# A change to a kernel

A Trainium2 kernel in raw Bass. Each change is traced through the code before it is run; then its result is given, and at the end why.

## The inputs

The reference program's inputs, by name, type and shape:

~~~text
x: float32 [16, 256, 256]
ctx_1024: float32 [16, 77, 256]
L0_attn_w_qkv: float32 [768, 256]
L0_attn_w_out: float32 [256, 256]
L0_attn_b_out: float32 [256]
L0_xattn_Wq: float32 [256, 256]
L0_xattn_bq: float32 [256]
L0_xattn_Wk: float32 [256, 256]
L0_xattn_bk: float32 [256]
L0_xattn_Wv: float32 [256, 256]
L0_xattn_bv: float32 [256]
L0_ffn_ln1_weight: float32 [256]
L0_ffn_ln1_bias: float32 [256]
L0_ffn_ln2_weight: float32 [256]
L0_ffn_ln2_bias: float32 [256]
L0_ffn_qkv_weight: float32 [384, 256]
L0_ffn_proj_weight: float32 [256, 256]
L0_ffn_router_weight: float32 [8, 256]
L0_ffn_moe_w1: float32 [8, 256, 512]
L0_ffn_moe_w2: float32 [8, 512, 256]
~~~

## The kernel

This version passes the check below. Parts that the changes do not touch are left out, as marked.

~~~python
from contextlib import ExitStack
import numpy as np
import concourse.bass as bass
from concourse import mybir
F32 = mybir.dt.float32
F32R = mybir.dt.float32r
BF16 = mybir.dt.bfloat16
I32 = mybir.dt.int32
U32 = mybir.dt.uint32
ALU = mybir.AluOpType
ACT = mybir.ActivationFunctionType
AX = mybir.AxisListType.X
P = 128
B, N, D = 16, 256, 256
TOKENS = B * N
C = D // P
T = N // P
HD = 16
CTX = 77
H, KV = 16, 4
REP = H // KV
# ... lines 22 to 27 left out
BLK = P // B
# ... lines 29 to 33 left out
LOW = -1e38
BIG = 3.4028234663852886e38
class Steps:
    def __init__(self, eng, sem):
        self.eng, self.sem, self.base, self.n = eng, sem, 0, 0
    def mark(self, ins):
        ins.then_inc(self.sem, 1)
        self.n += 1
        return self.base + self.n
    def need(self, value):
        self.eng.wait_ge(self.sem, value)
    def need_apart(self, value):
        wait_apart(self.eng, self.sem, value)
    def chain(self, ins):
        self.need(self.mark(ins))
    def repeat(self, count, per):
        entry = self.base + self.n
        with self.eng.Fori(0, count) as j:
            self.base, self.n = j * per + entry, 0
            yield j
            assert self.n == per, f"{self.n} steps a turn"
        self.base, self.n = entry + count * per, 0
def wait(eng, sem, value):
    if not isinstance(value, int) or value > 0:
        eng.wait_ge(sem, value)
def wait_apart(eng, sem, value):
    eng.wait_ge(sem, value)
    eng.nop(nofuse=True)
def bcast(ap, shape):
    return ap.to_broadcast(shape)
class Batch:
# ... lines 65 to 69 left out
    def there(self):
        return not isinstance(self.n, int) or 0 <= self.n < B
def upto(n):
    return min(n, B) if isinstance(n, int) else n
class Memory:
    def __init__(self, nc, stack, prefix):
        self.nc, self.stack, self.prefix = nc, stack, prefix
    def sb(self, name, shape, dt=F32):
        return self.stack.enter_context(self.nc.sbuf_tensor(f"{self.prefix}_{name}", shape, dt))
    def ps(self, name, shape):
        return self.stack.enter_context(self.nc.psum_tensor(f"{self.prefix}_{name}", shape, F32))
    def sem(self, name):
        return self.stack.enter_context(self.nc.semaphore(f"{self.prefix}_{name}"))
def split_products(nc, out, pairs, start=True, stop=True):
    for i, ((a_hi, a_lo), (b_hi, b_lo)) in enumerate(pairs):
        nc.tensor.matmul(out, a_hi, b_hi, start=(start and i == 0), stop=False)
        nc.tensor.matmul(out, a_hi, b_lo, start=False, stop=False)
        ins = nc.tensor.matmul(out, a_lo, b_hi, start=False, stop=(stop and i == len(pairs) - 1))
    return ins
def layer_norm_stats(steps, nc, rows, stats, mv, to_pool):
    k = rows.shape[1]
    for t in range(k):
        last = steps.mark(nc.vector.bn_stats(stats[:, t, :], rows[:, t, :]))
    steps.need_apart(last)
    for t in range(k):
        ins = nc.vector.bn_aggr(mv[:, t, :], stats[:, t, :])
        if t < k - 1:
            steps.mark(ins)
    ins.then_inc(to_pool, 1)
def context_keys(nc, mem_all, dram, const, kept):
# ... lines 100 to 178 stand in the diff
                        nc.vector.tensor_tensor(kept[name + "_lo"][:, cs, :], whole[name][:, cs, :],
                                                kept[name + "_hi"][:, cs, :].bitcast(F32), ALU.subtract).then_inc(weights_split, 1)
                dve.wait_ge(weights_split, C + 1)
# ... lines 182 to 204 stand in the diff
def two_attentions(nc, mem_all, dram, const, kept, keep):
    with ExitStack() as stack:
        m = Memory(nc, stack, "at")
        w_qkv_hi, w_out_hi, b_out, w_v, b_v = (kept[n] for n in ("w_qkv_hi", "w_out_hi", "b_out", "w_v", "b_v"))
        w_qkv_lo, w_out_lo = kept["w_qkv_lo"], kept["w_out_lo"]
        qk, k_bias, weights_in = kept["qk"], kept["k_bias"], kept["weights_in"]
        resid, x2_out = keep["resid"], keep["x2_out"]
        x_t = kept["x_t"]
        x_hi = [m.sb(f"x_hi{i}", [P, C, N], F32R) for i in range(2)]
        x_lo = [m.sb(f"x_lo{i}", [P, C, N], F32R) for i in range(2)]
        x_tok = [m.sb(f"x_tok{i}", [P, T, D]) for i in range(2)]
        e_q, r_q = m.sb("e_q", [P, C * N]), m.sb("r_q", [P, C * N])
        e_k, r_k = m.sb("e_k", [P, T, D]), m.sb("r_k", [P, T, D])
        q = [m.sb(f"q{i}", [P, C, N]) for i in range(2)]
        k = [m.sb(f"k{i}", [P, T, D]) for i in range(2)]
        v = [m.sb(f"v{i}", [P, T, C, P + 1]) for i in range(2)]
        kv_sum = m.sb("kv_sum", [P, C, P + P // HD])
# ... lines 222 to 244 left out
        p_sum = p_x1 = m.ps("p_sum_x1", [P, C, N])
        p_q = p_s = m.ps("p_q_s", [P, C, N])
        p_kv = [m.ps(f"p_kv{t}", [P, 2 * D]) for t in range(T)]
        p_num = [m.ps("p_num_v", [P, 2 * D]), m.ps("p_num_p", [P, 2 * D])]
        p_v, p_p = p_num
        p_out = p_att = m.ps("p_out_att", [P, 2, D])
        p_o = m.ps("p_o", [P, T, D])
        x_t_in = kept["x_t_in"]
        x_tok_in, ctx_in = ([m.sem(f"{n}{i}") for i in range(2)] for n in ("x_tok_in", "ctx_in"))
        s_ready, var_ready, var_done, rstd_ready = (
            [m.sem(f"{n}{i}") for i in range(2)] for n in ("s_ready", "var_ready", "var_done", "rstd_ready"))
        (ones_set, q_mm, kv_mm, sum_mm, num_mm, out_mm, q_exp, kv_act, att_mm, q_ready, k_ready, diag_ready, att_ready, att_high, att_split, x_high,
         x_split,
         bias_added, x1_ready, x1_bv_ready, x1_t_mm, s_mm, p_t_mm, v_mm, o_mm, x1_t_ready, sc_ready, exp_done,
         prob_t_ready, xv_ready, x2_ready, mean_scaled, shift_ready, own_var_step, x2_scale_ready, dve_step) = (m.sem(n) for n in (
             "ones_set", "q_mm", "kv_mm", "sum_mm", "num_mm", "out_mm", "q_exp", "kv_act", "att_mm", "q_ready", "k_ready",
             "diag_ready", "att_ready", "att_high", "att_split", "x_high", "x_split", "bias_added", "x1_ready", "x1_bv_ready", "x1_t_mm", "s_mm", "p_t_mm", "v_mm",
             "o_mm", "x1_t_ready", "sc_ready", "exp_done", "prob_t_ready", "xv_ready", "x2_ready", "mean_scaled", "shift_ready", "own_var_step", "x2_scale_ready", "dve_step"))
        def pipeline(step, repeat):
            for b in range(-1, 4):
                step(Batch(b // 2, b % 2))
            for j in repeat(B // 2 - 3):
                step(Batch(j + 2, 0))
                step(Batch(j + 2, 1))
            for b in range(B - 2, B + 3):
# ... lines 270 to 275 left out
        with nc.Block() as block:
            @block.sync
            def _(sp):
                def load_x_t(k):
                    wait(sp, x_split, k.n - 1)
                    sp.dma_start(x_t[k.par][:, :, :], dram["x_t"][:, :, bass.ds(k.n * N, N)]).then_inc(x_t_in[k.par], 16)
                def load_later_weights():
                    for name in ("ln1_w", "ln1_b", "ln2_w", "ln2_b"):
                        sp.dma_start(keep[name][:, :], dram[name]).then_inc(keep["weights_in"], 16)
                    for name in ("w_qkv2", "w_router"):
                        sp.dma_start(keep[name][:, :, :], dram[name]).then_inc(keep["weights_in"], 16)
                    for half in range(2):
                        sp.dma_start(keep["w_proj"][half * P // 2:(half + 1) * P // 2, :, :], dram["w_proj"])\
                          .then_inc(keep["weights_in"], 16)
                def load_experts(k):
                    sp.dma_start(keep["w1"][:, k.n:k.n + 1, :], dram["moe_w1_rows"][:, k.n:k.n + 1, :])\
                      .then_inc(keep["experts_in"], 16)
                    sp.dma_start(keep["w2"][:, 2 * k.n:2 * k.n + 2, :], dram["moe_w2_rows"][:, 2 * k.n:2 * k.n + 2, :])\
                      .then_inc(keep["experts_in"], 16)
                def load_rows(k):
                    if k.off(2).there:
                        load_x_t(k.off(2))
                    wait(sp, s_ready[0], k.n - 1)
                    sp.dma_start(x_tok[k.par][:, :, :], dram["x_rows"][:, bass.ds(k.n * T, T), :])\
                      .then_inc(x_tok_in[k.par], 16)
                def load_context(k):
                    wait(sp, v_mm, k.n - 1)
                    sp.dma_start(ctx_b[k.par][:, :, :], dram["ctx_t"][:, :, bass.ds(k.n * CTX, CTX)])\
                      .then_inc(ctx_in[k.par], 16)
                    load_experts(k)
                def place_rows(k):
                    sp.wait_ge(x2_ready, k.n + 1)
                    sp.wait_ge(x2_scale_ready, k.n + 1)
                    for t in range(T):
                        sp.dma_start(resid[bass.ds(k.n * BLK + t * (BLK // T), BLK // T), :, :], x2[k.par][:, t, :])\
                          .then_inc(x2_out[k.par], 16)
                for n in range(2):
                    load_rows(Batch(0, n))
                    load_context(Batch(0, n))
                load_later_weights()
                for n in range(2, B + 4):
                    if n < B:
                        load_rows(Batch(n // 2, n % 2))
                    if n >= 4:
                        place_rows(Batch((n - 4) // 2, n % 2))
                    if n < B:
                        load_context(Batch(n // 2, n % 2))
            @block.gpsimd
            def _(pool):
# ... lines 325 to 328 left out
                def root(which, turns):
                    wait_apart(pool, var_ready[which], turns)
                    nc.gpsimd.tensor_scalar(var[which][:, :], mv[which][:, :, 1], EPS, None, ALU.add).then_inc(var_done[which], 1)
                    pool.wait_ge(var_done[which], turns)
                    nc.gpsimd.tensor_tensor(rstd[which][:, :], var[which][:, :], const["minus_half"][:, 0:T], ALU.pow)\
# ... lines 334 to 338 left out
                def step(k):
                    ahead, nxt, pre, old = k.off(2), k.off(1), k.off(-1), k.off(-2)
                    if pre.there:
# ... lines 342 to 344 left out
                        nc.gpsimd.tensor_tensor(x1_bv[pre.par][:, :, :], x1[pre.par][:, :, :],
                                                bcast(b_v[:, :].unsqueeze(1), [P, T, D]), ALU.add).then_inc(x1_bv_ready, 1)
                    if nxt.there:
                        pool.wait_ge(x_tok_in[nxt.par], nxt.turn * 16 + 16)
                        nc.gpsimd.tensor_tensor(x_tok[nxt.par][:, :, :], x_tok[nxt.par][:, :, :],
                                                bcast(b_out[:, :].unsqueeze(1), [P, T, D]), ALU.add).then_inc(bias_added, 1)
                    if ahead.there:
                        x_low(ahead)
                    if old.there:
                        root(1, old.n + 1)
                        pool.wait_ge(rstd_ready[1], old.n + 1)
                        nc.gpsimd.tensor_tensor(scaled_mean[:, :], mv[1][:, :, 0], rstd[1][:, :], ALU.mult).then_inc(mean_scaled, 1)
                        nc.gpsimd.tensor_tensor(own_var[:, :], mv[1][:, :, 1], rstd[1][:, :], ALU.mult).then_inc(own_var_step, 1)
                        wait_apart(pool, mean_scaled, old.n + 1)
                        nc.gpsimd.tensor_scalar(shift[:, :], scaled_mean[:, :], -1.0, None, ALU.mult).then_inc(shift_ready, 1)
                        done = old.n * 3
                        pool.wait_ge(own_var_step, done + 1)
                        nc.gpsimd.tensor_tensor(own_var[:, :], own_var[:, :], rstd[1][:, :], ALU.mult).then_inc(own_var_step, 1)
                        wait_apart(pool, own_var_step, done + 2)
                        nc.gpsimd.tensor_scalar(own_var[:, :], own_var[:, :], EPS, None, ALU.add).then_inc(own_var_step, 1)
                        pool.wait_ge(own_var_step, done + 3)
                        wait(pool, x2_out[old.par], old.turn * T * 16)
                        nc.gpsimd.tensor_tensor(x2[old.par][:, :, D], own_var[:, :], const["minus_half"][:, 0:T], ALU.pow)\
# ... lines 368 to 371 left out
            def _(act):
# ... lines 373 to 377 left out
                def kv_features(k, t):
# ... lines 379 to 384 left out
                    nc.scalar.activation(v[k.par][:, t, :, 0:P], p_kv[t][:, D:2 * D].rearrange("p (c e) -> p c e", c=C),
                                         ACT.Copy).then_inc(kv_act, 1)
                def high_x(k):
                    act.wait_ge(x_t_in[k.par], k.turn * 16 + 16)
                    wait(act, kv_mm, (k.n - 1) * T)
                    nc.scalar.activation(x_hi[k.par][:, :, :], x_t[k.par][:, :, :], ACT.Copy).then_inc(x_high, 1)
                def high_att(k):
                    act.wait_ge(att_mm, k.n + 1)
                    wait(act, out_mm, k.n)
                    nc.scalar.activation(att_hi[:, :, :], p_att[:, :, :], ACT.Copy).then_inc(att_high, 1)
                def x1_t_copy(k):
                    act.wait_ge(x1_t_mm, k.n + 1)
                    wait(act, s_mm, k.n)
                    nc.scalar.activation(x1_t[:, :, :], p_x1[:, :, :], ACT.Copy).then_inc(x1_t_ready, 1)
# ... lines 399 to 404 left out
                def prob_t_copy(k):
                    act.wait_ge(p_t_mm, k.n + 1)
                    wait(act, o_mm, k.n)
                    nc.scalar.activation(prob_t[:, :, :], p_p[0:CTX, 0:T * P].rearrange("p (t n) -> p t n", t=T),
                                         ACT.Copy).then_inc(prob_t_ready, 1)
                def xv_copy(k):
                    act.wait_ge(v_mm, k.n + 1)
                    nc.scalar.activation(xv[:, :], p_v[0:CTX, 0:D], ACT.Copy).then_inc(xv_ready, 1)
                def normalise_and_store(k):
                    wait(act, x2_out[k.par], k.turn * T * 16)
                    act.wait_ge(shift_ready, k.n + 1)
                    for t in range(T):
                        ins = nc.scalar.activation(x2[k.par][:, t, 0:D], s[1][:, t, :], ACT.Identity,
                                                   bias=shift[:, t:t + 1], scale=rstd[1][:, t:t + 1])
# ... lines 419 to 443 left out
            def _(dve):
                steps = Steps(dve, dve_step)
                def q_combine(k):
                    dve.wait_ge(q_exp, k.n + 1)
                    wait(dve, num_mm, k.n - 1)
                    nc.vector.scalar_tensor_tensor(q[k.par][:, :, :].rearrange("p c n -> p (c n)"), e_q[:, :], 1.0, r_q[:, :],
                                                   ALU.min, ALU.add).then_inc(q_ready, 1)
                def k_combine(n):
                    dve.wait_ge(kv_act, n.n * T + T)
                    wait(dve, sum_mm, n.n - 1)
                    nc.vector.scalar_tensor_tensor(k[n.par][:, :, :], e_k[:, :, :], 1.0, r_k[:, :, :],
                                                   ALU.min, ALU.add).then_inc(k_ready, 1)
# ... lines 456 to 464 left out
                        ins = nc.vector.tensor_scalar(kv_sum[:, c, P:], const["head_mask"][:, :], p_sum[:, c, P:P + 1],
                                                      None, ALU.mult)
# ... lines 467 to 521 left out
                def scores(n):
# ... lines 523 to 528 left out
                    nc.vector.tensor_scalar(top[:, :], top[:, :], -1.0, None, ALU.mult).then_inc(sc_ready, 1)
# ... lines 530 to 553 left out
            def _(pe):
                def project_q(n):
# ... lines 556 to 558 left out
                    for o in range(C):
                        cols = slice(o * P, (o + 1) * P)
# ... lines 561 to 629 left out
                        ins = nc.tensor.transpose(p_p[0:CTX, t * P:(t + 1) * P], prob[:, t, :], const["identity"][:, :])
# ... lines 631 to 675 left out
class Banks:
    def __init__(self, m, name, banks, order):
        self.banks = banks
        self.full = [m.sem(f"{name}_full{i}") for i in range(len(banks))]
        self.free = [m.sem(f"{name}_free{i}") for i in range(len(banks))]
# ... lines 681 to 685 left out
    def fill(self, pe, *what):
# ... lines 687 to 692 left out
    def read(self, eng, *what):
        self.wait_full(eng, *what)
        bank, _ = self.turn(*what)
        return self.banks[bank], self.free[bank]
    def wait_read(self, eng, *what):
        bank, turn = self.turn(*what)
        eng.wait_ge(self.free[bank], turn + 1)
class Region:
    def __init__(self, nc, start, kbytes):
        self.nc, self.start, self.end = nc, start, start + kbytes * 1024
    def place(self, name, kbyte, shape, dt=F32):
        offset = self.start + int(kbyte * 1024)
# ... lines 705 to 710 left out
class ExpertWeights:
    def __init__(self, nc, m, keep, w1_hi, w2_hi):
# ... lines 713 to 716 left out
        self.high_made = {n: m.sem(f"{n}_high") for n in ("w1", "w2")}
        self.split = {n: m.sem(f"{n}_split") for n in ("w1", "w2")}
    def make_high(self, name, e):
        rows = slice(e * self.per[name], (e + 1) * self.per[name])
        self.nc.scalar.activation(self.high[name][:, rows, :], self.keep[name][:, rows, :], ACT.Copy).then_inc(self.high_made[name], 1)
# ... lines 722 to 726 left out
def second_half(nc, dram, const, keep):
    with ExitStack() as stack:
# ... lines 729 to 737 left out
        with nc.Block() as block:
            @block.sync
            def _(sp):
                moe["sync"](sp)
            @block.gpsimd
            def _(pool):
                attention["gpsimd"](pool)
                moe["gpsimd"](pool)
            @block.scalar
            def _(act):
                attention["scalar"](act)
                moe["scalar"](act)
            @block.vector
            def _(dve):
                attention["vector"](dve)
                moe["vector"](dve)
            @block.tensor
            def _(pe):
                attention["tensor"](pe)
                moe["tensor"](pe)
# ... lines 758 to 763 left out
def batch_axis_attention(nc, m, dram, const, keep, weights, early):
    HALF = P // 2
    w_qkv, w_proj, w_router, ln1_w, ln1_b, ln2_w, ln2_b = (
        keep[n] for n in ("w_qkv2", "w_proj", "w_router", "ln1_w", "ln1_b", "ln2_w", "ln2_b"))
    prefix, ones, ident_b, hidden_keys, own_kv = (const[n] for n in ("prefix", "ones", "ident_b", "hidden_keys", "own_kv"))
# ... lines 769 to 813 left out
    s = {n: m.sem(n) for n in names}
    keep["keep_done"] = s["keep_done"]
    def gpsimd_program(pool):
        done = s["pool_const"]
        nc.gpsimd.iota(experts[:, :], [[1, E]], base=0, channel_multiplier=0,
                       allow_small_or_imprecise_dtypes=True).then_inc(done, 1)
        nc.gpsimd.iota(segments[:, :], [[SEGMENT, E]], base=0, channel_multiplier=0,
                       allow_small_or_imprecise_dtypes=True).then_inc(done, 1)
# ... lines 822 to 825 left out
        nc.gpsimd.iota(tail_no[:, :], [[0, 1]], base=2 * TOKENS, channel_multiplier=1,
                       allow_small_or_imprecise_dtypes=True).then_inc(done, 1)
        nc.gpsimd.iota(tile_no[:, :], [[1, MOE_TILES]], base=0, channel_multiplier=0,
                       allow_small_or_imprecise_dtypes=True).then_inc(done, 1)
        nc.gpsimd.iota(tokens[:, :], [[1, TILES]], base=0, channel_multiplier=TILES,
                       allow_small_or_imprecise_dtypes=True).then_inc(done, 1)
# ... lines 832 to 834 left out
        steps = Steps(pool, s["pool_step"])
        def root(g):
# ... lines 837 to 839 left out
            steps.chain(nc.gpsimd.tensor_tensor(rstd_h[:, :], var[:, :], const["minus_half"][:, :], ALU.pow))
            steps.chain(nc.gpsimd.tensor_tensor(mean[:, :], mv_h[:, :, 0], rstd_h[:, :], ALU.mult))
            nc.gpsimd.tensor_scalar(shift_h[:, :], mean[:, :], -1.0, None, ALU.mult).then_inc(s["h_rstd"], 1)
# ... lines 843 to 845 left out
        def residual(g):
            pool.wait_ge(s["h_ready"], 2 * g + 2)
            for i in range(2):
                rows = resid[:, g * NI + 2 * i:g * NI + 2 * i + 2, 0:D]
                nc.gpsimd.tensor_tensor(rows, rows, h_rows[:, 2 * i:2 * i + 2, :], ALU.add).then_inc(s["keep_done"], 1)
# ... lines 851 to 863 left out
    def scalar_program(act):
        act.wait_ge(keep["weights_in"], 128)
        act.wait_ge(keep["experts_in"], 32 * B)
        for e in early[:2]:
            weights.make_high("w1", e)
        for par in range(2):
            act.wait_ge(x2_out[par], B // 2 * T * 16)
# ... lines 871 to 878 left out
        def second_rows(g):
# ... lines 880 to 884 left out
            for u in range(NI):
                ins = nc.scalar.activation(xh2[g % SENDS][:, u, 0:D], h_rows[:, u, :], ACT.Identity,
                                           bias=shift_h[:, u:u + 1], scale=rstd_h[:, u:u + 1])
# ... lines 888 to 921 left out
        def values(g, j):
# ... lines 923 to 926 left out
            nc.scalar.activation(v_diag[g % 2][:, 4 * j:4 * j + 4, :], bank[:, :].rearrange("p (b n) -> p b n", n=P),
                                 ACT.Copy).then_inc(free, 1)
        def outputs(g, y):
# ... lines 930 to 933 left out
            nc.scalar.activation(o_t[:, :, y, :].rearrange("p r (t b) -> p b r t", b=BLK),
                                 bank[:, :].rearrange("p (b r t) -> p b r t", b=BLK, r=REP), ACT.Copy).then_inc(free, 1)
# ... lines 936 to 979 left out
    def vector_program(dve):
        steps = Steps(dve, s["dve_step"])
# ... lines 982 to 985 left out
        def keys(g):
# ... lines 987 to 991 left out
            for ip in range(2):
                src = bank[:, ip * P:(ip + 1) * P].rearrange("p (t b) -> p b t", b=BLK).unsqueeze(2)
# ... lines 994 to 998 left out
        def values(g):
# ... lines 1000 to 1003 left out
            for ip in range(2):
                src = bank[:, 256 + ip * P:256 + (ip + 1) * P].rearrange("p (t b) -> p b t", b=BLK).unsqueeze(2)
# ... lines 1006 to 1023 left out
        def normalise_prob(g, i):
# ... lines 1025 to 1027 left out
            nc.vector.tensor_tensor(prob[i][:, :, :], prob[i][:, :, :],
                                    bcast(rec[i][:, :].unsqueeze(2), [P, 32, B]), ALU.mult).then_inc(s["prob_ready"], 1)
        added = {}
        def add(g, i):
# ... lines 1032 to 1088 left out
        for par in range(2):
            dve.wait_ge(x2_out[par], B // 2 * T * 16)
# ... lines 1091 to 1120 left out
    def tensor_program(pe):
# ... lines 1122 to 1147 left out
        def scores(g):
# ... lines 1149 to 1154 left out
            for b2 in range(BLK // 2):
                for ip in range(2):
                    cols = slice((b2 * 2 + ip) * HALF, (b2 * 2 + ip + 1) * HALF)
# ... lines 1158 to 1256 left out
def experts(nc, m, dram, const, keep, weights):
    count, experts, segments, one_e, tile_no = (keep[n] for n in ("count", "experts", "segments", "one_e", "tile_no"))
    n_tiles, up_to, before = m.sb("n_tiles", [P, E]), m.sb("up_to", [P, E]), m.sb("before", [P, E])
# ... lines 1260 to 1286 left out
    s = {n: m.sem(n) for n in names}
    xm_in = [m.sem(f"xm_in{i}") for i in range(2)]
    ym_out = [m.sem(f"ym_out{i}") for i in range(2)]
# ... lines 1290 to 1300 left out
    var_ready, var_done, rstd_ready, shift_ready, out_ready, sum_mm, sum_read = (
        m.sem(n) for n in ("var_ready", "var_done", "rstd_ready", "shift_ready", "out_ready", "sum_mm", "sum_read"))
    SETS = len(keep["banks"]) // 2
    y_in = [m.sem(f"y_in{j}") for j in range(len(TURNS))]
    out_stored = m.sem("out_stored")
# ... lines 1306 to 1309 left out
    def end_sync(sp):
        for par in range(2):
            sp.wait_ge(ym_out[par], 16 * (LAST // 2 + 1 - par))
# ... lines 1313 to 1328 left out
                nc.tensor.matmul(sums(j, h), const["identity"][:, :], keep["resid"][:, pair_of(j, h), 0:D], start=True, stop=False)
# ... lines 1330 to 1334 left out
                ins = nc.tensor.matmul(sums(j, h), const["identity"][:, :], y_rows[:, 0, pair_of(j, h), :], start=False, stop=True)
# ... lines 1336 to 1347 left out
            nc.gpsimd.tensor_tensor(en_rstd[par][:, 0:wide], en_var[par][:, 0:wide], const["minus_half"][:, 0:wide], ALU.pow)\
              .then_inc(rstd_ready, 1)
    def end_vector(dve, steps):
        V = nc.vector
        def move_mean(j):
# ... lines 1353 to 1355 left out
            V.scalar_tensor_tensor(en_shift[par][:, 0:wide], en_mv[par][:, 0:wide, 0], -1.0, en_rstd[par][:, 0:wide],
                                   ALU.mult, ALU.mult).then_inc(shift_ready, 1)
# ... lines 1358 to 1374 left out
    def end_scalar(act):
        for j, (first, wide) in enumerate(TURNS):
            par = j % 2
            act.wait_ge(shift_ready, j + 1)
            for t in range(wide):
                ins = nc.scalar.activation(out_rows[:, first + t, :], y_rows[:, 0, first + t, :], ACT.Identity,
                                           bias=en_shift[par][:, t:t + 1], scale=en_rstd[par][:, t:t + 1])
# ... lines 1382 to 1404 left out
    def sync_program(sp):
        store_tails(sp, 0, E // 2)
        sp.wait_ge(s["tails_out"], 16 * E)
        for i in range(SENDS):
            sp.wait_ge(keep["scattered"][i], (GROUPS + SENDS - 1 - i) // SENDS * NI * 2 * 16)
        sp.wait_ge(s["table_ready"], 1)
        def load(t, par):
            row = sp.value_load(first_i[0:1, bass.ds(t, 1)], min_val=0, max_val=E * SEGMENT - P)
            wait(sp, s["x_mm"], t - 1)
            wait(sp, s["token_ready"], t - 1)
            sp.dma_start(xm[par][:, :], dram["dispatched"][bass.ds(row, P), :]).then_inc(xm_in[par], 16)
# ... lines 1416 to 1436 left out
    def scalar_program(act):
        store_tails(act, E // 2, E)
        act.wait_ge(keep["keep_done"], GROUPS * 2)
        def x_copy(t, par):
            act.wait_ge(s["x_mm"], t + 1)
            wait(act, s["x_split"], t - 1)
            for c in range(C):
                ins = nc.scalar.activation(xm_t[par][:, c, :], p_x[:, c, :], ACT.Identity,
                                           bias=keep["ln2_b"][:, c:c + 1], scale=keep["ln2_w"][:, c:c + 1])
# ... lines 1446 to 1450 left out
        def hid_high(t, par):
            wait(act, s["y_mm"], t - 1)
            for half, cs in enumerate(HALVES):
                act.wait_ge(s["t_mm"], 2 * t + half + 1)
                nc.scalar.activation(hid_hi[par][:, cs, :], p_t[half], ACT.Copy).then_inc(s["hid_high"], 1)
# ... lines 1456 to 1459 left out
        def step(turn, t, par, more=True):
# ... lines 1461 to 1469 left out
    def vector_program(dve):
        V = nc.vector
        steps = Steps(dve, s["dve_step"])
# ... lines 1473 to 1499 left out
        def gates_and_homes(t, par):
            dve.wait_ge(s["token_ready"], t + 1)
            steps.chain(V.tensor_tensor(hit[:, :], token[par][:, 1:3],
                                        bcast(expert_f[:, bass.ds(t, 1)], [P, 2]), ALU.is_equal))
            steps.mark(V.tensor_tensor(hit_gate[:, :], hit[:, :], token[par][:, 3:5], ALU.mult))
            steps.chain(V.scalar_tensor_tensor(home_f[par][:, :], hit[:, 1:2], float(TOKENS), token[par][:, 0:1],
                                               ALU.mult, ALU.add))
            V.tensor_tensor(gate[par][:, :], hit_gate[:, 0:1], hit_gate[:, 1:2], ALU.add)\
# ... lines 1508 to 1519 left out
        def split_hidden(t, par):
            wait(dve, s["y_mm"], t - 1)
            for half, cs in enumerate(HALVES):
# ... lines 1523 to 1525 left out
        def y_gated(turn, t, par):
            wait(dve, ym_out[par], turn * 16)
            dve.wait_ge(s["home_ready"], t + 1)
            steps.mark(V.tensor_copy(home[par][:, :], home_f[par][:, :]))
            dve.wait_ge(s["y_mm"], t + 1)
            V.tensor_scalar(ym[par], p_y[par][:, 0:D], gate[par][:, 0:1], None, ALU.mult)\
# ... lines 1532 to 1543 left out
        def step(turn, t, par, more=True):
# ... lines 1545 to 1557 left out
    def tensor_program(pe):
        def turn_x(turn, t, par):
            pe.wait_ge(xm_in[par], turn * 16 + 16)
            wait(pe, s["x_ready"], t)
            for c in range(C):
                ins = nc.tensor.transpose(p_x[:, c, :], xm[par][:, c * P:(c + 1) * P], const["identity"][:, :])
            ins.then_inc(s["x_mm"], 1)
        def pairs(hi, lo, w_hi, w_lo, per, expert):
            own_hi, own_lo = (w[:, bass.ds(expert * per, per), :] for w in (w_hi, w_lo))
            return [((hi[:, c, :], lo[:, c, :]), (own_hi[:, c, :], own_lo[:, c, :])) for c in range(per)]
        def up(t, par, expert):
            pe.wait_ge(s["x_split"], t + 1)
            wait(pe, s["hid_ready"], t - 1)
            split_products(nc, p_h[par][:, :], pairs(x_hi[par], x_lo[par], w1_hi, w1_lo, C, expert))\
                .then_inc(s["h_mm"], 1)
        def turn_hidden(t, par):
            pe.wait_ge(s["hid_ready"], t + 1)
            wait(pe, s["hid_split"], 2 * t)
            for half in range(2):
                for c in range(K4 // 2):
                    cols = slice((half * K4 // 2 + c) * P, (half * K4 // 2 + c + 1) * P)
                    ins = nc.tensor.transpose(p_t[half][:, c, :], hid[par][:, cols], const["identity"][:, :])
                ins.then_inc(s["t_mm"], 1)
        def down(t, par, expert):
            wait(pe, s["y_ready"], t - 1)
            parts = pairs(hid_hi[par], hid_lo[par], w2_hi, w2_lo, K4, expert)
            for half, cs in enumerate(HALVES):
# ... lines 1585 to 1603 left out
        def step(turn, t, par, more=True):
# ... lines 1605 to 1612 left out
            turn_hidden(t, par)
            down(t, par, expert_of(par))
        pe.wait_ge(s["table_ready"], 1)
        moe_pipeline(first, step, end, plain_repeat(pe))
        end_tensor(pe)
    return {"sync": sync_program, "gpsimd": gpsimd_program, "scalar": scalar_program, "vector": vector_program, "tensor": tensor_program}
def constants(nc, m, dram):
    const = {
        "identity": m.sb("identity", [P, P]),
        "head_mask": m.sb("head_mask", [P, 8]),
        "minus_half": m.sb("minus_half", [P, NI]),
        "prefix": m.sb("prefix", [P, P], BF16),
        "ones": m.sb("ones", [P, P], BF16),
        "ident_b": m.sb("ident_b", [P, P], BF16),
        "hidden_keys": m.sb("hidden_keys", [P, 512], BF16),
        "own_kv": m.sb("own_kv", [P, KV]),
    }
# ... lines 1630 to 1669 stand in the diff
        m = Memory(nc, stack, "all")
        def scratch(name, shape):
            return nc.dram_tensor(name, shape, F32, kind="Internal").ap()
        rows = "(t p) d -> p t d"
        dram = dict(dram)
        dram["x_rows"] = dram["x"].rearrange(rows, p=P)
        dram["moe_w1_rows"] = dram["moe_w1"].rearrange("p e c f -> p (e c) f")
        dram["moe_w2_rows"] = dram["moe_w2"].rearrange("p e k h -> p (e k) h")
        dram["dispatched"] = scratch("dispatched", [E * SEGMENT, ROW])
        dram["results"] = scratch("results", [2 * TOKENS + P, D])
        dram["results_of"] = [dram["results"][k * TOKENS:(k + 1) * TOKENS, :].rearrange("(p i) d -> p i d", p=P)
                              for k in range(2)]
        dram["out_group"] = dram["out"].rearrange("(p i) d -> p i d", p=P)
        const = constants(nc, m, dram)
        keep = {"resid": m.sb("resid", [P, TILES, D + 1]), "x2_out": [m.sem(f"x2_out{i}") for i in range(2)],
                "w1": m.sb("w1", [P, E * C, F]), "w2": m.sb("w2", [P, E * K4, D]), "experts_in": m.sem("experts_in"),
                "w_qkv2": m.sb("w_qkv2", [P, C, (REP + 2) * KV * HD]),
                "w_proj": m.sb("w_proj", [P, REP, D]), "w_router": m.sb("w_router", [P, C, E]), "weights_in": m.sem("weights_in")}
        keep |= {name: m.sb(name, [P, C]) for name in ("ln1_w", "ln1_b", "ln2_w", "ln2_b")}
        with ExitStack() as attention_stack:
            n = Memory(nc, attention_stack, "shared")
            kept = {"w_qkv_hi": n.sb("w_qkv_hi", [P, C, 3 * D], F32R), "w_qkv_lo": n.sb("w_qkv_lo", [P, C, 3 * D], F32R),
                    "w_out_hi": n.sb("w_out_hi", [P, C, D], F32R), "w_out_lo": n.sb("w_out_lo", [P, C, D], F32R),
                    "w_v": n.sb("w_v", [P, C, D]),
                    "x_t": [n.sb(f"x_t{i}", [P, C, N]) for i in range(2)], "x_t_in": [n.sem(f"x_t_in{i}") for i in range(2)],
                    "b_out": n.sb("b_out", [P, D]), "b_v": n.sb("b_v", [P, D]), "qk": n.sb("qk", [P, C, B * CTX]),
                    "k_bias": n.sb("k_bias", [P, B * CTX]), "weights_in": n.sem("weights_in")}
            context_keys(nc, m, dram, const, kept)
            two_attentions(nc, m, dram, const, kept, keep)
        keep |= {
# ... lines 1700 to 1707 left out
            "scattered": [m.sem(f"scattered{i}") for i in range(SENDS)],
        }
        second_half(nc, dram, const, keep)
def kernel(x, ctx_1024, L0_attn_w_qkv, L0_attn_w_out, L0_attn_b_out, L0_xattn_Wq, L0_xattn_bq, L0_xattn_Wk, L0_xattn_bk,
           L0_xattn_Wv, L0_xattn_bv, L0_ffn_ln1_weight, L0_ffn_ln1_bias, L0_ffn_ln2_weight, L0_ffn_ln2_bias,
           L0_ffn_qkv_weight, L0_ffn_proj_weight, L0_ffn_router_weight, L0_ffn_moe_w1, L0_ffn_moe_w2):
    from concourse import bacc
    from concourse.bass_utils import run_bass_kernel_spmd
    def dense(a):
        return np.ascontiguousarray(a)
    def features_first(a):
        return dense(np.asarray(a).T.reshape(C, P, -1).transpose(1, 0, 2))
    def columns(a):
        return dense(np.asarray(a).reshape(C, P).T)
    def heads_by_turn(rows):
        return rows.reshape(KV, REP, HD, D).transpose(1, 0, 2, 3).reshape(H * HD, D)
    x_rows = np.asarray(x).reshape(TOKENS, D)
    arrays = {
        "x": dense(x_rows),
        "x_t": features_first(x_rows),
        "w_qkv": features_first(L0_attn_w_qkv),
        "w_out": features_first(L0_attn_w_out),
# ... lines 1730 to 1736 stand in the diff
        "xb_v": dense(L0_xattn_bv),
        "w_qkv2": features_first(np.concatenate([heads_by_turn(np.asarray(L0_ffn_qkv_weight)[:H * HD]),
                                                 np.asarray(L0_ffn_qkv_weight)[H * HD:]])),
        "w_proj": dense(heads_by_turn(np.asarray(L0_ffn_proj_weight).T).reshape(REP, KV * HD, D).transpose(1, 0, 2)),
        "w_router": features_first(L0_ffn_router_weight),
        "moe_w1": dense(np.asarray(L0_ffn_moe_w1).reshape(E, C, P, F).transpose(2, 0, 1, 3)),
        "moe_w2": dense(np.asarray(L0_ffn_moe_w2).reshape(E, K4, P, D).transpose(2, 0, 1, 3)),
        "ln1_w": columns(L0_ffn_ln1_weight),
        "ln1_b": columns(L0_ffn_ln1_bias),
        "ln2_w": columns(L0_ffn_ln2_weight),
        "ln2_b": columns(L0_ffn_ln2_bias),
    }
    nc = bacc.Bacc("TRN2", target_bir_lowering=False, num_devices=1)
    dram = {
        name: nc.dram_tensor(f"in_{name}_dram", a.shape, mybir.dt.from_np(a.dtype), kind="ExternalInput").ap()
        for name, a in arrays.items()
    }
    dram["out"] = nc.dram_tensor("out_0_dram", (TOKENS, D), F32, kind="ExternalOutput").ap()
    decoder_kernel(nc, dram)
    r = run_bass_kernel_spmd(nc, [{f"in_{name}_dram": a for name, a in arrays.items()}], core_ids=[0])
    return r.results[0]["out_0_dram"].reshape(B, N, D)
~~~

## The check

Each version is built for the chip and then run in the instruction-level simulator with its race detector on. The run must end, and the outputs must be finite and agree with the reference within bounds. A version can fail by a data race, a semaphore race, a deadlock, NaN or inf, wrong values, a read of memory that it has not written, or a refusal by the build. The simulator fills memory that was never written with NaN and refuses most reads of bytes that still belong to an earlier tile. The race detector takes semaphore waits and drains, with what follows from them, as order. Queue order serves between TensorE's matmuls and transposes, except in the row-tile case below; on another engine it does not order a compute instruction's write after an earlier compute instruction's read, whatever the distance. It also counts as data races, when nothing orders them, two engines on one PSUM bank and 32-partition quadrant, reads included; two matmuls from different row tiles of one tiling mode into one bank and quadrant; and two Pool instructions in which different Q7 cores both read or both write the same 16 partitions, the cores being counted from each operand's start partition. A wait on an engine's compute instruction covers its earlier compute instructions. Most reads of SBUF or PSUM bytes last written under another tensor's name are refused, padding included.

## Change 1, to the kernel above

~~~diff
--- before.py
+++ after.py
@@ -100,79 +100,87 @@
     KEYS = B * CTX
     PIECES = 4
     CH = KEYS // PIECES
-    SPLIT_AFTER = PIECES * C + 4
+    SPLIT_AFTER = 4
     qk, k_bias = kept["qk"], kept["k_bias"]
     with ExitStack() as stack:
         m = Memory(nc, stack, "ck")
-        w_q, w_k = m.sb("w_q", [P, C, D]), m.sb("w_k", [P, C, D])
+        w_k = m.sb("w_k", [P, C, D])
+        w_q_bq = m.sb("w_q_bq", [P, C, D + P])
         whole = {name: m.sb(name, list(kept[name + "_hi"].shape)) for name in ("w_qkv", "w_out")}
         b_q, b_k = m.sb("b_q", [P, C]), m.sb("b_k", [P, C])
-        b_q_cols = m.sb("b_q_cols", [P, C, P])
+        mixed = m.sb("mixed", [P, C, D + P])
+        offset = m.sb("offset", [P, C + 1])
         ctx_t = m.sb("ctx_t", [P, C, KEYS])
-        k_t = m.sb("k_t", [P, C, KEYS])
+        p_mixed = [m.ps(f"p_mixed{c}", [P, 512]) for c in range(C)]
+        p_offset = m.ps("p_offset", [P, 512])
         p_set = [m.ps(f"p_set{i}", [P, 512]) for i in range(4)]
         wk_in, wq_in, biases_in = m.sem("wk_in"), m.sem("wq_in"), m.sem("biases_in")
         ctx_in = [m.sem(f"ctx_in{i}") for i in range(PIECES)]
-        bq_cols, piece_mm = m.sem("bq_cols"), m.sem("piece_mm")
+        bq_cols, mixed_mm, act_mixed, dve_mixed, piece_mm = (
+            m.sem(n) for n in ("bq_cols", "mixed_mm", "act_mixed", "dve_mixed", "piece_mm"))
         weights_high, weights_split = m.sem("weights_high"), m.sem("weights_split")
         act_read, dve_read = m.sem("act_read"), m.sem("dve_read")
         w_parts = {SPLIT_AFTER + 2 * c: ("w_qkv", slice(c, c + 1)) for c in range(C)} | {SPLIT_AFTER + 2 * C: ("w_out", slice(0, C))}
-        part_in = [m.sem(f"part_in{i}") for i in range(C + 1)]
-        pieces = [("k", o, ch) for ch in range(PIECES) for o in range(C)]
-        for ch in range(PIECES):
-            pieces += [("qk", o, ch) for o in range(C)] + [("bias", 0, ch)]
+        parts_in = m.sem("parts_in")
+        pieces = [(o, ch) for ch in range(PIECES) for o in range(C + 1)]
+        def out_of(o, ch):
+            cols = slice(ch * CH, (ch + 1) * CH)
+            return qk[:, o, cols] if o < C else k_bias[:, cols]
+        def columns_of(o):
+            return slice(o * P, (o + 1) * P)
         def wait_read(eng, n):
             eng.wait_ge(dve_read if n % 2 else act_read, n // 2 + 1)
         with nc.Block() as block:
             @block.sync
             def _(sp):
                 sp.dma_start(w_k[:, :, :], dram["xw_k"]).then_inc(wk_in, 16)
+                sp.dma_start(w_q_bq[:, :, 0:D], dram["xw_q"]).then_inc(wq_in, 16)
                 for ch in range(PIECES):
                     cols = slice(ch * CH, (ch + 1) * CH)
                     sp.dma_start(ctx_t[:, :, cols], dram["ctx_t"][:, :, cols]).then_inc(ctx_in[ch], 16)
-                sp.dma_start(w_q[:, :, :], dram["xw_q"]).then_inc(wq_in, 16)
                 for c in range(C):
-                    sp.dma_start(whole["w_qkv"][:, c, :], dram["w_qkv"][:, c, :]).then_inc(part_in[c], 16)
-                sp.dma_start(whole["w_out"][:, :, :], dram["w_out"]).then_inc(part_in[C], 16)
+                    sp.dma_start(whole["w_qkv"][:, c, :], dram["w_qkv"][:, c, :]).then_inc(parts_in, 16)
+                sp.dma_start(whole["w_out"][:, :, :], dram["w_out"]).then_inc(parts_in, 16)
                 for i in range(2):
                     sp.dma_start(kept["x_t"][i][:, :, :], dram["x_t"][:, :, i * N:(i + 1) * N]).then_inc(kept["x_t_in"][i], 16)
                 sp.dma_start(kept["w_v"][:, :, :], dram["xw_v"]).then_inc(kept["weights_in"], 16)
+            @block.gpsimd
+            def _(pool):
+                const["on_gpsimd"](pool)
             @block.scalar
             def _(act):
+                act.dma_start(b_q[:, :], dram["xb_q"]).then_inc(biases_in, 16)
                 act.dma_start(b_k[:, :], dram["xb_k"]).then_inc(biases_in, 16)
-                act.dma_start(b_q[:, :], dram["xb_q"]).then_inc(biases_in, 16)
                 act.dma_start(kept["b_out"][:, :], dram["b_out"].partition_broadcast(P)).then_inc(kept["weights_in"], 16)
                 act.dma_start(kept["b_v"][:, :], dram["xb_v"].partition_broadcast(P)).then_inc(kept["weights_in"], 16)
-                act.wait_ge(biases_in, 32)
+                act.wait_ge(mixed_mm, 1)
+                nc.scalar.activation(mixed[:, 0, :], p_mixed[0][:, 0:D + P], ACT.Copy).then_inc(act_mixed, 1)
+                act.wait_ge(dve_mixed, 2)
                 for n in range(0, len(pieces), 2):
-                    kind, o, ch = pieces[n]
-                    cols = slice(ch * CH, (ch + 1) * CH)
+                    o, ch = pieces[n]
                     act.wait_ge(piece_mm, n + 1)
-                    src = p_set[n % 4][:, 0:CH]
-                    if kind == "k":
-                        ins = nc.scalar.activation(k_t[:, o, cols], src, ACT.Identity, bias=b_k[:, o:o + 1])
-                    else:
-                        ins = nc.scalar.activation(qk[:, o, cols] if kind == "qk" else k_bias[:, cols], src, ACT.Copy)
-                    ins.then_inc(act_read, 1)
+                    nc.scalar.activation(out_of(o, ch), p_set[n % 4][:, 0:CH], ACT.Identity, bias=offset[:, o:o + 1])\
+                      .then_inc(act_read, 1)
                     if n in w_parts:
                         name, cs = w_parts[n]
-                        act.wait_ge(part_in[(n - SPLIT_AFTER) // 2], 16)
+                        act.wait_ge(parts_in, (C + 1) * 16)
                         nc.scalar.activation(kept[name + "_hi"][:, cs, :], whole[name][:, cs, :], ACT.Copy)\
                             .then_inc(weights_high, 1)
             @block.vector
             def _(dve):
+                const["on_vector"](dve)
                 dve.wait_ge(biases_in, 32)
-                nc.vector.tensor_copy(b_q_cols[:, :, :], bcast(b_q[:, :].unsqueeze(2), [P, C, P])).then_inc(bq_cols, 1)
+                nc.vector.tensor_copy(w_q_bq[:, :, D:], bcast(b_q[:, :].unsqueeze(2), [P, C, P])).then_inc(bq_cols, 1)
+                dve.wait_ge(mixed_mm, 2)
+                nc.vector.tensor_copy(mixed[:, 1, :], p_mixed[1][:, 0:D + P]).then_inc(dve_mixed, 1)
+                dve.wait_ge(mixed_mm, C + 1)
+                nc.vector.tensor_copy(offset[:, :], p_offset[:, 0:C + 1]).then_inc(dve_mixed, 1)
+                dve.wait_ge(dve_mixed, 2)
                 for n in range(1, len(pieces), 2):
-                    kind, o, ch = pieces[n]
-                    cols = slice(ch * CH, (ch + 1) * CH)
+                    o, ch = pieces[n]
                     dve.wait_ge(piece_mm, n + 1)
-                    src = p_set[n % 4][:, 0:CH]
-                    if kind == "k":
-                        ins = nc.vector.tensor_scalar(k_t[:, o, cols], src, b_k[:, o:o + 1], None, ALU.add)
-                    else:
-                        ins = nc.vector.tensor_copy(qk[:, o, cols] if kind == "qk" else k_bias[:, cols], src)
-                    ins.then_inc(dve_read, 1)
+                    nc.vector.tensor_scalar(out_of(o, ch), p_set[n % 4][:, 0:CH], offset[:, o:o + 1], None, ALU.add)\
+                      .then_inc(dve_read, 1)
                     if n - 1 in w_parts:
                         name, cs = w_parts[n - 1]
                         dve.wait_ge(weights_high, (n - 1 - SPLIT_AFTER) // 2 + 1)
@@ -182,23 +190,30 @@
             @block.tensor
             def _(pe):
                 pe.wait_ge(wk_in, 16)
-                for n, (kind, o, ch) in enumerate(pieces):
+                pe.wait_ge(wq_in, 16)
+                pe.wait_ge(bq_cols, 1)
+                for c in range(C):
+                    for f in range(C):
+                        ins = nc.tensor.matmul(p_mixed[c][:, 0:D + P], w_k[:, f, columns_of(c)], w_q_bq[:, f, :],
+                                               start=(f == 0), stop=(f == C - 1))
+                    ins.then_inc(mixed_mm, 1)
+                pe.wait_ge(biases_in, 32)
+                for o in range(C + 1):
+                    for f in range(C):
+                        ins = nc.tensor.matmul(p_offset[:, o:o + 1], w_q_bq[:, f, columns_of(o)], b_k[:, f:f + 1],
+                                               start=(f == 0), stop=(f == C - 1))
+                ins.then_inc(mixed_mm, 1)
+                pe.wait_ge(act_mixed, 1)
+                pe.wait_ge(dve_mixed, 1)
+                for n, (o, ch) in enumerate(pieces):
                     cols = slice(ch * CH, (ch + 1) * CH)
                     if n >= 4:
                         wait_read(pe, n - 4)
-                    if kind == "k":
+                    if o == 0:
                         pe.wait_ge(ctx_in[ch], 16)
-                        pairs = [(w_k[:, c, o * P:(o + 1) * P], ctx_t[:, c, cols]) for c in range(C)]
-                    else:
-                        if kind == "qk" and o == 0:
-                            pe.wait_ge(wq_in, 16)
-                            pe.wait_ge(bq_cols, 1)
-                            for c in range(C):
-                                wait_read(pe, ch * C + c)
-                        pairs = [(w_q[:, c, o * P:(o + 1) * P] if kind == "qk" else b_q_cols[:, c, :], k_t[:, c, cols])
-                                 for c in range(C)]
-                    for i, (lhs, rhs) in enumerate(pairs):
-                        ins = nc.tensor.matmul(p_set[n % 4][:, 0:CH], lhs, rhs, start=(i == 0), stop=(i == C - 1))
+                    for c in range(C):
+                        ins = nc.tensor.matmul(p_set[n % 4][:, 0:CH], mixed[:, c, columns_of(o)], ctx_t[:, c, cols],
+                                               start=(c == 0), stop=(c == C - 1))
                     ins.then_inc(piece_mm, 1)
                 wait_read(pe, len(pieces) - 1)
                 wait_read(pe, len(pieces) - 2)
@@ -1630,40 +1645,38 @@
     row_i, row_f, col_f, limit = m.sb("row_i", [P, 1], I32), m.sb("row_f", [P, 1]), m.sb("col_f", [P, B]), m.sb("limit", [P, B])
     identity, head_mask, prefix = const["identity"], const["head_mask"], const["prefix"]
     step, dve_step = m.sem("const_step"), m.sem("const_dve_step")
-    with nc.Block() as block:
-        @block.gpsimd
-        def _(pool):
-            nc.gpsimd.memset(identity[:, :], 0.0).then_inc(step, 1)
-            nc.gpsimd.memset(head_mask[:, :], 1.0).then_inc(step, 1)
-            nc.gpsimd.memset(const["minus_half"][:, :], -0.5).then_inc(step, 1)
-            nc.gpsimd.memset(prefix[:, :], 1.0).then_inc(step, 1)
-            nc.gpsimd.memset(const["ones"][:, :], 1.0).then_inc(step, 1)
-            nc.gpsimd.iota(row_i[:, :], [[0, 1]], base=0, channel_multiplier=1).then_inc(step, 1)
-            nc.gpsimd.iota(col_f[:, :], [[1, B]], base=0, channel_multiplier=0,
-                           allow_small_or_imprecise_dtypes=True).then_inc(step, 1)
-            pool.wait_ge(step, 7)
-            nc.gpsimd.affine_select(out=identity[:, :], in_=identity[:, :], compare_op=ALU.not_equal,
-                                    fill=1.0, base=0, pattern=[[-1, P]], channel_multiplier=1).then_inc(step, 1)
-            nc.gpsimd.affine_select(out=head_mask[:, :], in_=head_mask[:, :], compare_op=ALU.is_ge,
-                                    fill=0.0, base=0, pattern=[[-HD, 8]], channel_multiplier=1).then_inc(step, 1)
-            nc.gpsimd.affine_select(out=prefix[:, :], in_=prefix[:, :], compare_op=ALU.is_gt, fill=0.0, base=0,
-                                    pattern=[[1, P]], channel_multiplier=-1).then_inc(step, 1)
-            pool.wait_ge(step, 10)
-            nc.gpsimd.affine_select(out=head_mask[:, :], in_=head_mask[:, :], compare_op=ALU.is_ge,
-                                    fill=0.0, base=HD - 1, pattern=[[HD, 8]], channel_multiplier=-1).then_inc(step, 1)
-            pool.wait_ge(step, 11)
-        @block.vector
-        def _(dve):
-            steps = Steps(dve, dve_step)
-            dve.wait_ge(step, 11)
-            steps.chain(nc.vector.tensor_scalar(row_i[:, :], row_i[:, :], B - 1, None, ALU.bitwise_and))
-            steps.chain(nc.vector.tensor_copy(row_f[:, :], row_i[:, :]))
-            steps.chain(nc.vector.tensor_scalar(limit[:, :], col_f[:, :], row_f[:, 0:1], None, ALU.is_le))
-            steps.chain(nc.vector.tensor_scalar(limit[:, :], limit[:, :], -1.0, -LOW, ALU.add, ALU.mult))
-            steps.mark(nc.vector.tensor_copy(const["hidden_keys"][:, :].rearrange("p (n t) -> p n t", t=B),
-                                             bcast(limit[:, :].unsqueeze(1), [P, 32, B])))
-            steps.mark(nc.vector.tensor_copy(const["ident_b"][:, :], identity[:, :]))
-            steps.chain(nc.vector.tensor_tensor(const["own_kv"][:, :], head_mask[:, 0:KV], head_mask[:, KV:2 * KV], ALU.add))
+    def on_gpsimd(pool):
+        nc.gpsimd.memset(identity[:, :], 0.0).then_inc(step, 1)
+        nc.gpsimd.memset(head_mask[:, :], 1.0).then_inc(step, 1)
+        nc.gpsimd.memset(const["minus_half"][:, :], -0.5).then_inc(step, 1)
+        nc.gpsimd.memset(prefix[:, :], 1.0).then_inc(step, 1)
+        nc.gpsimd.memset(const["ones"][:, :], 1.0).then_inc(step, 1)
+        nc.gpsimd.iota(row_i[:, :], [[0, 1]], base=0, channel_multiplier=1).then_inc(step, 1)
+        nc.gpsimd.iota(col_f[:, :], [[1, B]], base=0, channel_multiplier=0,
+                       allow_small_or_imprecise_dtypes=True).then_inc(step, 1)
+        pool.wait_ge(step, 7)
+        nc.gpsimd.affine_select(out=identity[:, :], in_=identity[:, :], compare_op=ALU.not_equal,
+                                fill=1.0, base=0, pattern=[[-1, P]], channel_multiplier=1).then_inc(step, 1)
+        nc.gpsimd.affine_select(out=head_mask[:, :], in_=head_mask[:, :], compare_op=ALU.is_ge,
+                                fill=0.0, base=0, pattern=[[-HD, 8]], channel_multiplier=1).then_inc(step, 1)
+        nc.gpsimd.affine_select(out=prefix[:, :], in_=prefix[:, :], compare_op=ALU.is_gt, fill=0.0, base=0,
+                                pattern=[[1, P]], channel_multiplier=-1).then_inc(step, 1)
+        pool.wait_ge(step, 10)
+        nc.gpsimd.affine_select(out=head_mask[:, :], in_=head_mask[:, :], compare_op=ALU.is_ge,
+                                fill=0.0, base=HD - 1, pattern=[[HD, 8]], channel_multiplier=-1).then_inc(step, 1)
+        pool.wait_ge(step, 11)
+    def on_vector(dve):
+        steps = Steps(dve, dve_step)
+        dve.wait_ge(step, 11)
+        steps.chain(nc.vector.tensor_scalar(row_i[:, :], row_i[:, :], B - 1, None, ALU.bitwise_and))
+        steps.chain(nc.vector.tensor_copy(row_f[:, :], row_i[:, :]))
+        steps.chain(nc.vector.tensor_scalar(limit[:, :], col_f[:, :], row_f[:, 0:1], None, ALU.is_le))
+        steps.chain(nc.vector.tensor_scalar(limit[:, :], limit[:, :], -1.0, -LOW, ALU.add, ALU.mult))
+        steps.mark(nc.vector.tensor_copy(const["hidden_keys"][:, :].rearrange("p (n t) -> p n t", t=B),
+                                         bcast(limit[:, :].unsqueeze(1), [P, 32, B])))
+        steps.mark(nc.vector.tensor_copy(const["ident_b"][:, :], identity[:, :]))
+        steps.chain(nc.vector.tensor_tensor(const["own_kv"][:, :], head_mask[:, 0:KV], head_mask[:, KV:2 * KV], ALU.add))
+    const |= {"on_gpsimd": on_gpsimd, "on_vector": on_vector}
     return const
 def decoder_kernel(nc, dram):
     with ExitStack() as stack:
@@ -1730,7 +1743,7 @@
         "b_out": dense(L0_attn_b_out),
         "ctx_t": features_first(np.asarray(ctx_1024).reshape(-1, D)),
         "xw_q": dense(np.asarray(L0_xattn_Wq).reshape(C, P, D).transpose(1, 0, 2)),
-        "xw_k": features_first(L0_xattn_Wk),
+        "xw_k": dense(np.asarray(L0_xattn_Wk).reshape(C, P, D).transpose(1, 0, 2)),
         "xw_v": features_first(L0_xattn_Wv),
         "xb_q": columns(L0_xattn_bq),
         "xb_k": columns(L0_xattn_bk),
~~~

### Trace

**Step 1. Inventory, in diff order.**
- Setup: `SPLIT_AFTER` becomes 4. `w_q`, `b_q_cols` and `k_t` go; `w_q_bq`, `mixed` and `offset` arrive. PSUM gains `p_mixed` (2) and `p_offset`. Semaphores `mixed_mm`, `act_mixed` and `dve_mixed` are new, and one `parts_in` replaces three. `pieces` becomes 12 `(o, ch)` pairs.
- SP: `w_q_bq[:, :, 0:D]` is loaded second, and weight parts signal `parts_in`.
- Pool: runs `const["on_gpsimd"]` in this block.
- ACT: the `biases_in` wait goes. It copies `p_mixed[0]`, waits for `dve_mixed`, then drains even pieces.
- DVE: runs `on_vector`, fills the bias columns, copies `p_mixed[1]` and `p_offset`, then drains odd pieces.
- PE: forms the mixed matrix and offsets, then 12 pieces of two matmuls.
- Constants: the separate Block becomes two functions stored in `const`.
- Host: `xw_k` gets the layout of `xw_q`.

**Step 2. Is the algebra still the same?** Before, `k = Wk ctx + b_k`, `qk[o] = sum_f Wq[f,o] k[f]`, and `k_bias = sum_f b_q[f] k[f]`. The new `xw_k` puts `Wk[c*P+p, d]` at `[p, c, d]`, so the partition is the key feature f and the free index is the context feature. `matmul(p_mixed[c][:, 0:D + P], w_k[:, f, columns_of(c)], w_q_bq[:, f, :])` computes `lhsT.T @ rhs`, which is the sum over f of Wk[f, c] times Wq[f, o]. Columns 256 to 383 carry b_q replicated. In the pieces, `mixed[:, c, columns_of(o)]` has context features on partitions and o as its columns, and `ctx_t[:, c, cols]` has context features on partitions. The contraction matches. The old layout of `xw_k` would have been wrong here; the host hunk supplies the required one.

**Step 3. Offsets.** `p_offset[:, o:o+1]` receives the sum over f of `w_q_bq[:, f, columns_of(o)].T @ b_k[:, f:f+1]`. For o=0 and o=1 this is Wq^T b_k by output block; for o=2 it is b_q·b_k on every row. `columns(a)` places feature `c*P+p` at `[p, c]`, the same f order. Every drain adds `offset[:, o:o+1]`, including o=2 into `k_bias`. The algebra holds.

**Step 4. Do the three groups in one bank of `p_offset` destroy each other?** Each start clears written-bits for the whole bank, and the Trainium skill's PSUM page says that only bits are cleared, not data. The order is o=0 f=0 (start), o=0 f=1, then o=1 f=0. Group 0 has finished before group 1 clears its bits, and no column is revisited. Groups are never open together, so columns 0, 1 and 2 keep their sums.

**Step 5. PSUM room and widths.** Seven tensors of `[P, 512]` fp32 take 2 KiB each: seven of eight banks. Output widths are 384, 1 and CH = 1232/4 = 308, all at most 512. No matmul crosses a bank.

**Step 6. SBUF.** Per partition, 2048 + 1024 + 9856 bytes leave; 3072 + 3072 + 12 bytes arrive. The block shrinks.

**Step 7. The mixed phase on PE.** PE waits `wk_in` 16, `wq_in` 16 and `bq_cols` 1. The last is raised by DVE's copy into `w_q_bq[:, :, D:]`, whose source is covered by `biases_in` 32. The DMA writes only columns 0 to 255, so it and DVE touch disjoint bytes. `b_k` is read after PE's own wait on `biases_in` 32, which is both DMAs' full total. `mixed_mm` goes 1, 2, 3.

**Step 8. Readers of that phase.** ACT at `mixed_mm` 1 reads `p_mixed[0]` while PE writes `p_mixed[1]`, a different bank. DVE at 2 reads `p_mixed[1]` while PE writes `p_offset`, another bank. DVE at `C + 1` = 3 reads `p_offset[:, 0:3]`, exactly the written columns. ACT and DVE never share a bank here.

**Step 9. Can PE or a drain use `mixed` or `offset` early?** PE waits `act_mixed` 1 and `dve_mixed` 1. Only DVE raises `dve_mixed`, first from the `mixed[:, 1, :]` copy, so value 1 cannot come from the offset copy instead. Both halves are written over all 384 columns. For `offset` as a pointer scalar, the Trainium skill's VectorE page warns of stale reads between consecutive instructions on that engine; `dve.wait_ge(dve_mixed, 2)` stands between the copy and the loop. ACT has the same wait. Both are closed by those lines.

**Step 10. Piece loop.** n=0 is (0,0) in bank 0, after `ctx_in[0]`; ACT drains at `piece_mm` 1 and raises `act_read` to 1. n=1 is (1,0) in bank 1, drained by DVE. n=4 is (1,1) in bank 0 and first waits `act_read` 1. The ctx wait for ch=1 was made at n=3, where o=0, so n=4 follows it on PE. n=7 is (1,2) in bank 3: it waits for piece 3, `dve_read` 2. n=11 is (2,3): it waits for piece 7, `dve_read` 4. The tail waits `dve_read` 6 and `act_read` 6, and each engine drains six pieces. Even banks belong to ACT and odd ones to DVE. Destinations `qk[:, 0]`, `qk[:, 1]` and `k_bias` at four column ranges are each written once.

**Step 11. Weight splits.** `w_parts` keys are 4, 6 and 8. ACT meets them at n=4, 6, 8, and DVE at n=5, 7, 9, all below 12. DVE's `weights_high` waits are 1, 2, 3. `parts_in` is awaited at (C+1)*16 = 48, the sum of all three loads, so partial counts from several DMAs cannot meet it. DVE's subtracts read `whole` after `weights_high`, which follows ACT's wait on 48. `weights_split` reaches 3, the awaited `C + 1`.

**Step 12. Was the removed constants Block protecting something?** In this block no one but `on_gpsimd` and `on_vector` touches `identity`, `head_mask`, `prefix`, `ones`, `minus_half`, `row_i` or `col_f`. Pool retains waits 7, 10 and 11. DVE waits `step` 11 before its in-place `row_i` write, and each dependent operation is chained. Its last `chain` waits for the earlier marked copies as well. The first printed users are in `two_attentions`, in a later Block. The printed decoder code between `constants` and `context_keys` only allocates. `const |=` rebinds a local that the closures see, so `const["on_gpsimd"]` resolves.

**Step 13. Deadlock search.** DVE waits for Pool, which waits only for itself. PE waits for DVE's `bq_cols`, which needs only DMAs and Pool. ACT starts its DMAs before any wait. PE's piece 0 needs the two copies, which need `mixed_mm` 1 and 2, raised before it. ACT stalled at `parts_in` depends only on SP, whose queue holds no wait. There is no cycle.

**Step 14. Operand legality and numbers.** The new ACT and DVE operations read fp32 PSUM and write fp32 SBUF, with one PSUM input each. The matmuls read fp32 SBUF. Pool touches no PSUM. Reassociating Wk and Wq changes only fp32 rounding; a routing decision close to a tie could move, which the printed lines cannot measure.

**Step 15. Weighing.** No fault was found. The riskiest new access is the read of `offset` as a per-partition scalar by both drains right after DVE writes it, closed by `wait_ge(dve_mixed, 2)` on each engine. The shared `p_offset` bank comes next, closed by its sequential groups. What remains is rounding near a routing tie. The forecast is a pass.

Verdict before the run: it passes the check (chance of passing: 91 in 100).

### Result

The version passed the check.

## Why change 1 passed

A near version failed with a semaphore race:

~~~text
SemaphoreRace: DVE (I-129) increments semaphore 118:ck_mixed_ready from 2 to 3 and is not ordered after PE (I-167)'s wait for it >= 2, which can be met by Activation (I-89) (incremented it to 1) and also by this update: on hardware the wait may pass after either.
~~~

From that version to this one (the hunks that bear on the fault; 2 others are left out):

~~~diff
--- before.py
+++ after.py
@@ -117,9 +117,10 @@
         wk_in, wq_in, biases_in = m.sem("wk_in"), m.sem("wq_in"), m.sem("biases_in")
         ctx_in = [m.sem(f"ctx_in{i}") for i in range(PIECES)]
-        bq_cols, mixed_mm, mixed_ready, piece_mm = m.sem("bq_cols"), m.sem("mixed_mm"), m.sem("mixed_ready"), m.sem("piece_mm")
+        bq_cols, mixed_mm, act_mixed, dve_mixed, piece_mm = (
+            m.sem(n) for n in ("bq_cols", "mixed_mm", "act_mixed", "dve_mixed", "piece_mm"))
         weights_high, weights_split = m.sem("weights_high"), m.sem("weights_split")
         act_read, dve_read = m.sem("act_read"), m.sem("dve_read")
         w_parts = {SPLIT_AFTER + 2 * c: ("w_qkv", slice(c, c + 1)) for c in range(C)} | {SPLIT_AFTER + 2 * C: ("w_out", slice(0, C))}
-        part_in = [m.sem(f"part_in{i}") for i in range(C + 1)]
+        parts_in = m.sem("parts_in")
         pieces = [(o, ch) for ch in range(PIECES) for o in range(C + 1)]
         def out_of(o, ch):
@@ -154,6 +155,6 @@
                 act.dma_start(kept["b_v"][:, :], dram["xb_v"].partition_broadcast(P)).then_inc(kept["weights_in"], 16)
                 act.wait_ge(mixed_mm, 1)
-                nc.scalar.activation(mixed[:, 0, :], p_mixed[0][:, 0:D + P], ACT.Copy).then_inc(mixed_ready, 1)
-                act.wait_ge(mixed_ready, C + 1)
+                nc.scalar.activation(mixed[:, 0, :], p_mixed[0][:, 0:D + P], ACT.Copy).then_inc(act_mixed, 1)
+                act.wait_ge(dve_mixed, 2)
                 for n in range(0, len(pieces), 2):
                     o, ch = pieces[n]
@@ -172,8 +173,8 @@
                 nc.vector.tensor_copy(w_q_bq[:, :, D:], bcast(b_q[:, :].unsqueeze(2), [P, C, P])).then_inc(bq_cols, 1)
                 dve.wait_ge(mixed_mm, 2)
-                nc.vector.tensor_copy(mixed[:, 1, :], p_mixed[1][:, 0:D + P]).then_inc(mixed_ready, 1)
-                dve.wait_ge(mixed_mm, 3)
-                nc.vector.tensor_copy(offset[:, :], p_offset[:, 0:C + 1]).then_inc(mixed_ready, 1)
-                dve.wait_ge(mixed_ready, C + 1)
+                nc.vector.tensor_copy(mixed[:, 1, :], p_mixed[1][:, 0:D + P]).then_inc(dve_mixed, 1)
+                dve.wait_ge(mixed_mm, C + 1)
+                nc.vector.tensor_copy(offset[:, :], p_offset[:, 0:C + 1]).then_inc(dve_mixed, 1)
+                dve.wait_ge(dve_mixed, 2)
                 for n in range(1, len(pieces), 2):
                     o, ch = pieces[n]
@@ -203,5 +204,6 @@
                                                start=(f == 0), stop=(f == C - 1))
                 ins.then_inc(mixed_mm, 1)
-                pe.wait_ge(mixed_ready, C)
+                pe.wait_ge(act_mixed, 1)
+                pe.wait_ge(dve_mixed, 1)
                 for n, (o, ch) in enumerate(pieces):
                     cols = slice(ch * CH, (ch + 1) * CH)
~~~

The fragile place is the hand-off of `mixed` to PE. ACT writes `mixed[:, 0, :]`, DVE writes `mixed[:, 1, :]`, and PE must have both before piece 0. The lines that keep this right are `pe.wait_ge(act_mixed, 1)` and `pe.wait_ge(dve_mixed, 1)`. Each semaphore has one incrementing engine. Only the ACT copy raises `act_mixed`, and the first raise of `dve_mixed` is the copy of half 1. The offset copy raises it to 2 and cannot stand in for either.

In the near version one `mixed_ready` took all three increments and PE waited for `C`, which is 2. Its message has Activation (I-89) raising it to 1 and DVE (I-129) raising it from 2 to 3, unordered after PE (I-167)'s wait for 2. DVE (I-129) is likely the `offset` copy. That copy needs `mixed_mm` at 3, which PE raises just before its wait. The two DVE updates alone can therefore make 2 while ACT's half is missing, and PE would multiply by an unwritten `mixed[:, 0, :]` (not run on a chip).

The rule, from the message: a wait must not be one that an increment it did not count can help to meet, unless that increment is ordered after the wait or after the increments that the wait counted. The drains' `wait_ge(dve_mixed, 2)` needs both DVE increments, so it covers `offset` too.

The trace in hindsight. The forecast was right. Step 9 decided it: it notes that only DVE raises `dve_mixed`, first from the half 1 copy, so the offset copy cannot meet PE's wait. Step 15 ranks the `offset` read above this hand-off, where the near version failed.

One detail is false. Step 12 says "`const |=` rebinds a local that the closures see": on a dict it updates the same object in place, and `context_keys` finds the functions through its `const` argument. The conclusion stands.

Recounted and right: 12 pieces, seven banks, 384 and 308 columns, 48 for `parts_in`, tail waits of 6 and 6, weight splits at 4, 6 and 8. The pass settles step 14's rounding doubt for the check's inputs.

To carry over. When several engines each produce part of an operand, check that no subset of the increments on a shared semaphore that can land before the wait passes, including later ones for another buffer, can reach the consumer's count without one of the parts; a count per producing engine closes this where that engine's increments of it are all on compute instructions, as here.
